# A change to a kernel

A Trainium2 kernel in raw Bass. Each change is traced through the code before it is run; then its result is given, and at the end why.

## The inputs

The reference program's inputs, by name, type and shape:

~~~text
x: float32 [1250, 768]
src: int32 [41250]
dst: int32 [41250]
L0_gnn_W: float32 [768, 768]
L0_gnn_b: float32 [768]
L1_gnn_W1: float32 [768, 1024]
L1_gnn_a_src1: float32 [4, 256]
L1_gnn_a_dst1: float32 [4, 256]
L1_gnn_b1: float32 [1024]
L1_gnn_g1: float32 [1024]
L1_gnn_be1: float32 [1024]
L1_gnn_Wr1: float32 [768, 1024]
L1_gnn_br1: float32 [1024]
L1_gnn_W2: float32 [1024, 768]
L1_gnn_a_src2: float32 [1, 768]
L1_gnn_a_dst2: float32 [1, 768]
L1_gnn_b2: float32 [768]
L1_gnn_g2: float32 [768]
L1_gnn_be2: float32 [768]
L1_gnn_Wr2: float32 [1024, 768]
L1_gnn_br2: float32 [768]
~~~

## The kernel

This version passes the check below. Parts that the changes do not touch are left out, as marked.

~~~python
from contextlib import ExitStack
import concourse.bass as bass
from concourse import mybir
P = 128
N = 1250
T = -(-N // P)
NP = T * P
LAST = N - (T - 1) * P
E = 41250
ET = -(-E // P)
D = 768
KD = D // P
H, HID = 4, 256
HC = H * HID
KH = HC // P
HS = HID + 2
XS = D + 2
WSCALE = 64.0
# ... lines 19 to 22 left out
WD = 16
NB = NP // WD
SUBS = P // WD
# ... lines 26 to 49 left out
C1 = 5
W1C = C1 * P
PSLOTS = 5
ESLOTS = 6
# ... lines 54 to 61 stand in the diff
EARLY = len(NORM_AT)
LAYER2 = ["tr2", "x0", "tr3", "x1", "x2", "tr4", "x3", "tr5", "x4", "tr6", "r0", "x5", "tr7", "r1", "tr8", "x6", "tr9", "x7", "x8", "x9"]
# ... lines 64 to 67 left out
HALVES = T // C1
E2SLOTS, F2SLOTS = 4, 2
AHEAD = 2
# ... lines 71 to 77 stand in the diff
    return banks_read(users[-1] // C1, users[-1] % C1 + 1) if users else 0
def banks_read(ch, n):
    return ch * 2 * C1 + n
# ... lines 81 to 83 left out
KB = 1024
def gnn_program(nc, x, src, dst, W0, b0, W1, a_src1, a_dst1, b1, g1, be1, Wr1, br1,
                W2, a_src2, a_dst2, b2, g2, be2, Wr2, br2, out):
    dt = mybir.dt
    f32, f16, bf16, i32, i16, u16 = dt.float32, dt.float16, dt.bfloat16, dt.int32, dt.int16, dt.uint16
# ... lines 89 to 91 left out
    with ExitStack() as ctx:
        def sem(name):
            return ctx.enter_context(nc.semaphore(name))
        ARENA = 207 * KB
        arena = ctx.enter_context(nc.sbuf_tensor("arena", [P, ARENA // 4], f32))
        psum = ctx.enter_context(nc.psum_tensor("psum", [P, 8 * 512], f32))
        def at(byte, shape, dtype, parts=P):
            n = 1
            for s in shape:
                n *= s
            size = n * bytes_of[dtype]
            assert byte % 4 == 0 and byte + size <= ARENA, (byte, shape)
            v = arena[0:parts, byte // 4:byte // 4 + -(-size // 4)]
            if dtype != f32:
                v = v.bitcast(dtype)
            v = v[:, 0:n]
            if len(shape) == 2:
                v = v.rearrange("p (a b) -> p a b", a=shape[0])
            elif len(shape) == 3:
                v = v.rearrange("p (a b c) -> p a b c", a=shape[0], b=shape[1])
            return v
        pos = 0
        def small(shape, dtype, parts=P):
            nonlocal pos
            v = at(pos, shape, dtype, parts)
            n = 1
            for s in shape:
                n *= s
            pos += -(-n * bytes_of[dtype] // 4) * 4
            return v
        ident = small([P], f32)
# ... lines 123 to 126 left out
        ones_h = small([2], f16)
        half = small([T], f32)
# ... lines 129 to 135 stand in the diff
        stats = small([2, 6], f32)
        mv = small([2], f32)
        veps = small([1], f32)
        rstd = small([1], f32)
# ... lines 140 to 150 left out
        uv = small([8, T], f32)
# ... lines 152 to 161 left out
        par_rows = at(4 * KB, [4, HC], f32)
        CT = at(20 * KB, [T, NP], u16)
        assert T * NP * 2 == 25 * KB
# ... lines 165 to 173 stand in the diff
        assert 4 * ETP + 4 * NB <= 16 * 10 * T + 8 * C1
        RING = G * (T * WD + P) * 2
        ring_key = [at(4 * KB + i * RING, [GP, T * WD, 2], f16) for i in range(KSLOTS)]
# ... lines 177 to 210 left out
        x1t_hi = at(95 * KB, [KD, NP], f16)
        x1t_lo = at(110 * KB, [KD, NP], f16)
# ... lines 213 to 216 left out
        xl = [xl_pairs[h // 2][:, h % 2] for h in range(H)]
        a_junk = at(180 * KB, [8, HID], bf16)
# ... lines 219 to 234 stand in the diff
        w2 = [w2_rows[:, k] for k in range(KH - 1)] + [w2_last]
        assert 45 * KB + (KH - 1) * W2_ROW <= 66 * KB + 64
# ... lines 237 to 271 left out
        p_deg, p_flag = bank(7, 2 * T), psum[0:1, 512 * 7 + 32:512 * 7 + 33]
        p_neg = [psum[:, 512 * i:512 * i + NP // 2].bitcast(f16) for i in (6, 0)]
# ... lines 274 to 279 stand in the diff
        p_row2 = [psum[:, 3072:3072 + W2C], psum[:, 0:W2C]]
# ... lines 281 to 287 stand in the diff
        uv_d = nc.dram_tensor("uv_scratch", [8 * NP], f32).ap()
# ... lines 289 to 303 stand in the diff
            ln2_var ln2_rstd r2_in0 r2_in1 r2_used out_ok out_dma
            par_b0 par_a1s par_a1d par_br1 par_b1 par_g1 par_be1 par_a2s par_a2d par_br2 par_b2 par_g2 par_be2
# ... lines 306 to 310 left out
            def steps_done(new=0):
                nonlocal here
                here += new
                return here + before
# ... lines 315 to 340 left out
        def _(sp):
# ... lines 342 to 348 left out
            def weights(i, ks=None):
                for k in ks if ks is not None else range(W_ROWS[i][1]):
                    q = W_FIRST[i] + k
                    slots = len(W_STAGE[i])
                    before = q - (slots if k >= slots else 6)
                    if before >= 0:
                        sp.wait_ge(S["w_hi"], before + 1)
                        sp.wait_ge(S["w_lo"], before + 1)
                    sp.dma_start(W_STAGE[i][k % slots], W_ROWS[i][0][k * P:(k + 1) * P, :]).then_inc(S[f"w_in{q % 6}"], 16)
# ... lines 358 to 382 left out
            for h in range(3):
                sp.dma_start(as_row[h], everywhere(as_d[h * NP:(h + 1) * NP])).then_inc(S[f"asr{h}"], 16)
            sp.wait_ge(S["w_lo"], W_FIRST[3])
            dot_row(0)
            dot_row(1)
            def rows(c, h):
                sp.wait_ge(S["uv_free"], c * H + h + 1)
# ... lines 390 to 397 stand in the diff
                    sp.wait_ge(S["uv_rows"], 1)
                    sp.dma_start(uv_d.rearrange("(r p) -> r p", p=P), rows_sb).then_inc(S["uv_dram"], 16)
# ... lines 400 to 417 stand in the diff
            residual(1)
# ... lines 419 to 423 left out
            sp.wait_ge(S["w2a_ok"], KH - 1)
            weights(3, [0])
            sp.wait_ge(S["w2a_ok"], KH)
            weights(3, [1])
            for name, row, slot in (("par_br2", br2, 3), ("par_be2", be2, 2)):
                sp.dma_start(par_rows[:, slot, 0:D], everywhere(row)).then_inc(S[name], 16)
            sp.dma_start(r_early, x1_d[0]).then_inc(S["xb_in0"], 16)
            rows(1, 1)
# ... lines 432 to 449 stand in the diff
                sp.wait_ge(S["r2_sb"], t + 1)
                sp.dma_start(r2_d[t], r_early if t < AHEAD_R else r2_st[t % 2]).then_inc(S[f"r2_out{t % 2}"], 16)
# ... lines 452 to 458 stand in the diff
            sp.wait_ge(S["neg_out"], 16)
            sp.wait_ge(S["xl2_done"], T)
            for t in range(T):
                sp.dma_start(neg2[t], neg_d[:, t * NP:(t + 1) * NP]).then_inc(S[f"x_in{t}"], 16)
# ... lines 463 to 476 left out
            for m in range(2):
                cols = slice(m * D // 2, (m + 1) * D // 2)
# ... lines 479 to 482 left out
        def _(pool):
# ... lines 484 to 492 left out
            pool.iota(t_io, [[1, EG * P]], base=0, **loose).then_inc(S["iotas"], 1)
            pool.memset(ident, 0.0).then_inc(S["ident_ok"], 1)
            pool.memset(ident_w, 0.0).then_inc(S["ident_ok"], 1)
            pool.wait_ge(S["ident_ok"], 2)
            for m, shift, width in ((ident, 0, P), (ident_w, SELF, SELF + T * WD)):
                pool.affine_select(out=m, in_=m, compare_op=ALU.not_equal, fill=1.0, base=shift,
                                   pattern=[[-1, width]], channel_multiplier=1).then_inc(S["ident_ok"], 1)
            pool.wait_ge(S["ident_ok"], 4)
            pool.tensor_scalar(less_h, ident_h, -1.0, None, ALU.mult).then_inc(S["iotas"], 1)
# ... lines 502 to 516 stand in the diff
            pool.wait_ge(S["dinv_ok"], 1)
            pool.tensor_tensor(dinv, deg, half, ALU.pow).then_inc(S["dinv_ok"], 1)
            pool.sem_inc(S["gcn_rstd"], 1)
            with pool.Fori(0, T) as t:
# ... lines 521 to 530 stand in the diff
            pool.wait_ge(S["w_lo"], W_FIRST[2])
            for pair in xl_pairs:
# ... lines 533 to 557 stand in the diff
                    pool.memset(xl2_hi[:, :, D:D + 2], 1.0).then_inc(S["xl2_ones"], 1)
            pool.wait_ge(S["h1_ok"], T)
            param("par_g2", g2, 1, D)
            param("par_b2", b2, 0, D)
            pool.sem_inc(S["ln2_rstd"], 1)
            def root(n, js):
                pool.wait_ge(S["ln2_var"], n + 1)
                pool.wait_ge(S["ln2_rstd"], n + 1)
                pool.tensor_tensor(rstd2[:, js], veps2[:, js], half[:, js], ALU.pow).then_inc(S["ln2_rstd"], 1)
# ... lines 567 to 573 left out
        def _(pe):
            pe.wait_ge(S["ident_ok"], 4)
            pe.wait_ge(S["keys_prep"], 2)
            for g in range(EG):
# ... lines 578 to 593 stand in the diff
                    pe.wait_ge(S["h_read"], t - 1)
                else:
                    pe.wait_ge(S["ident_ok"], 4)
# ... lines 597 to 612 left out
            def product(o, lhs, rhs, t, kn, width, ks=None, begun=False):
                for k in ks or range(kn):
                    for n, part in enumerate(lhs):
                        for m, w in enumerate(rhs[:2 - n]):
                            for a in range(0, width, 512):
                                b = min(a + 512, width)
                                ins = pe.matmul(o[:, a:b], part[:, k, ds(t * P, P)], w[:, k, a:b],
                                                start=(not begun and k == 0 and n == 0 and m == 0), stop=(k == kn - 1 and n == 1))
                return ins
            NODE_PARTS = {"hh": (xt_hi, w0_hi), "lh": (xt_lo, w0_hi), "hl": (xt_hi, w0_lo)}
            def node_parts(t, k, names, counted=False):
                for name in names:
                    part, w = NODE_PARTS[name]
# ... lines 626 to 657 left out
            def count_block(b, counted):
# ... lines 659 to 663 left out
                t, row = b // SUBS, b % SUBS * WD
# ... lines 665 to 707 left out
            for q in range(T * KD - HELD, T * KD):
# ... lines 709 to 715 stand in the diff
            with pe.Fori(0, T // 2) as i:
# ... lines 717 to 735 left out
            pe.sem_inc(S["x1t_lo_ok"], 2)
            pe.sem_inc(S["xl_read"], 2)
# ... lines 738 to 743 left out
            for what, t, *k in X1_ORDER:
# ... lines 745 to 757 left out
                elif what == "part":
                    if k[0] == 0:
                        if t == 0:
                            pe.wait_ge(S["gcn_read"], T + 2)
                            pe.wait_ge(S["w_lo"], W_FIRST[2])
                        pe.wait_ge(S["x1t_lo_ok"], t + 3)
                        pe.wait_ge(S["xl_read"], t + 1)
# ... lines 765 to 767 left out
                elif t >= 2:
                    pe.wait_ge(S["x1t_lo_ok"], t + 3)
# ... lines 770 to 792 stand in the diff
                for k in ks:
                    for n, part in enumerate((h1t_hi[t], h1t_lo[t])):
                        for m, w in enumerate(rhs[:2 - n]):
# ... lines 796 to 799 left out
            def xl2_tile(t):
                pe.wait_ge(S["h1t_lo_ok"], t + 1)
                product2(p_x[X2_SLOT[t]], t, W2_WIDE, range(KH), XS).then_inc(S["xl2_done"], 1)
# ... lines 803 to 809 stand in the diff
            def attend1(n):
                ch, k = n // T, n % T
                pe.wait_ge(S["pf_ok"], n + 1)
# ... lines 813 to 820 stand in the diff
            for n in range(H * T):
                attend1(n)
            for n in range(H * T):
# ... lines 824 to 854 left out
            for t in range(AHEAD_R, T):
# ... lines 856 to 861 left out
                elif t in UV2_AT:
                    half = UV2_AT.index(t)
# ... lines 864 to 891 left out
        def _(act):
            def cast(out_, in_, signal, scale=1.0):
                act.activation(out_, in_, ACT.Copy, scale=scale).then_inc(signal, 1)
            def weights(i, ks=None):
                for k in ks if ks is not None else range(W_ROWS[i][1]):
                    q = W_FIRST[i] + k
                    act.wait_ge(S[f"w_in{q % 6}"], 16 * (q // 6 + 1))
                    cast(W_PARTS[i][0][k], W_STAGE[i][k % len(W_STAGE[i])], S["w_hi"], WSCALE)
# ... lines 900 to 927 left out
            for t in range(T):
# ... lines 929 to 931 left out
                act.activation(hs_hi[:, t, :], h_sb[:, t, :], ACT.Copy, scale=dinv[:, t:t + 1]).then_inc(S["hs_hi_ok"], 1)
            act.wait_ge(S["hs_lo_ok"], T)
            weights(1)
            for what, t, *_ in X1_ORDER:
                if what == "tr":
                    act.wait_ge(S["x1_tr"], t + 1)
                    cast(x1t_hi[:, :, t * P:(t + 1) * P], p_tr[t % 2].rearrange("p (k n) -> p k n", k=KD), S["x1t_hi_ok"])
                elif what == "xl":
# ... lines 940 to 958 stand in the diff
                    first = ATT_BANKS[ch][a]
                    act.activation(ssum[:, a:b], p_att[:, first:first + b - a, HID:HID + 1].rearrange("p j n -> p (j n)"), ACT.Copy)
                for j in range(C1):
                    cast(att[ch // H * C1 + j][:, ch % H * HID:(ch % H + 1) * HID], p_att[:, ATT_BANKS[ch][j], 0:HID], S["att_read"])
            def scale(ch):
                act.wait_ge(S["rsum_ok"], ch + 1)
                act.wait_ge(S["att_read"], banks_read(ch, C1))
                for j in range(C1):
                    part = att[ch // H * C1 + j][:, ch % H * HID:(ch % H + 1) * HID]
                    act.activation(part, part, ACT.Copy, scale=rsum[:, j:j + 1]).then_inc(S["att_read"], 1)
            def exps(n):
                ch, k, s = n // T, n % T, n % ESLOTS
                if k == EVICT_AT and ch:
                    evict(ch - 1)
                if k == SCALE_AT and ch:
                    scale(ch - 1)
                act.wait_ge(S["larger_ok"], n + 1)
# ... lines 976 to 982 stand in the diff
                if n in W2_AT:
                    k = W2_AT.index(n)
                    act.wait_ge(S["p_free"], (H + 1 + (k > 2) + (k == KH - 1)) * T)
                    weights(3, [k])
                    if k == KH - 1:
                        act.wait_ge(S["w2a_split"], 2)
# ... lines 989 to 1017 stand in the diff
            act.wait_ge(S["as2_rows"], 1)
            cast(as2_row[:, 0:1024], p_as2[0], S["asr2"])
            cast(as2_row[:, 1024:NP], p_as2[1], S["asr2"])
            def shift_rows(half):
                act.wait_ge(S["uv2_rows"], half + 1)
                for part, row in enumerate((u2_row, v2_row)):
                    cast(row[:, half * W2C:(half + 1) * W2C], p_row2[part], S["uvr2"])
            def exps2(n):
                half, k = n // T, n % T
# ... lines 1027 to 1052 left out
        def _(dve):
            steps_done, enter_loop, leave_loop = step_count()
            def weights(i, ks=None):
                for k in ks if ks is not None else range(W_ROWS[i][1]):
                    q = W_FIRST[i] + k
                    dve.wait_ge(S[f"w_in{q % 6}"], 16 * (q // 6 + 1))
                    dve.wait_ge(S["w_hi"], q + 1)
                    dve.scalar_tensor_tensor(W_PARTS[i][1][k], W_STAGE[i][k % len(W_STAGE[i])], WSCALE, W_PARTS[i][0][k],
                                             ALU.mult, ALU.subtract).then_inc(S["w_lo"], 1)
# ... lines 1062 to 1064 left out
            dve.tensor_reduce(tmm[:, 0, :], dst_f, axis=AX.X, op=ALU.min).then_inc(S["keys_prep"], 1)
            dve.tensor_reduce(tmm[:, 1, :], dst_f, axis=AX.X, op=ALU.max).then_inc(S["keys_prep"], 1)
# ... lines 1067 to 1070 left out
            dve.scalar_tensor_tensor(key_f, hi_i, float(KS), dst_f, ALU.mult, ALU.add).then_inc(S["keys_prep"], 1)
            dve.tensor_copy(lo_f, lo_i).then_inc(S["keys_prep"], 1)
# ... lines 1073 to 1076 left out
            dve.wait_ge(S["iotas"], 1)
# ... lines 1078 to 1084 stand in the diff
            dve.scalar_tensor_tensor(r_b, p_min, thr[:, 1:2], r_a, ALU.is_lt, ALU.mult).then_inc(S["dve"], 1)
            dve.wait_ge(S["dve"], steps_done(1))
            dve.scalar_tensor_tensor(r_c, r_b, -RANGE_BIG, t_io, ALU.mult, ALU.add).then_inc(S["dve"], 1)
            dve.wait_ge(S["dve"], steps_done(1))
            dve.scalar_tensor_tensor(r_d, t_io, 1.0, r_b, ALU.add, ALU.mult).then_inc(S["dve"], 1)
# ... lines 1090 to 1094 left out
            dve.tensor_scalar(span[:, 0:1], span[:, 0:1], RANGE_BIG, None, ALU.add).then_inc(S["dve"], 1)
            dve.wait_ge(S["dve"], steps_done(1))
            dve.tensor_scalar(span[:, 1:2], span[:, 1:2], 1.0, None, ALU.max).then_inc(S["dve"], 1)
            dve.wait_ge(S["dve"], steps_done(1))
# ... lines 1099 to 1110 stand in the diff
            dve.tensor_tensor(groups, end_t, first_t, ALU.subtract).then_inc(S["dve"], 1)
            dve.wait_ge(S["dve"], steps_done(1))
            dve.tensor_scalar(groups, groups, float(G - 1), float(G_INVERSE), ALU.add, ALU.mult).then_inc(S["dve"], 1)
# ... lines 1114 to 1117 left out
            dve.tensor_scalar(g_latest, groups, float(-G), float(ETP), ALU.mult, ALU.add).then_inc(S["dve"], 1)
# ... lines 1119 to 1130 left out
            def xt_low(t):
                dve.wait_ge(S["xt_hi_ok"], t + 1)
                cols = slice(t * P, (t + 1) * P)
# ... lines 1134 to 1153 left out
            def low_counts(t):
                dve.wait_ge(S["blk_free"], (t + 1) * SUBS)
                cols = slice(t * P, (t + 1) * P)
                dve.tensor_tensor(c_lo[:, t], CT[:, :, cols], c_hi[:, :, cols], ALU.subtract).then_inc(S["clo_ok"], 1)
# ... lines 1158 to 1166 left out
                    dve.tensor_scalar(key_s[(t + 1) % 2], key_s[t % 2], float(-P), None, ALU.add).then_inc(S["key_shift"], 1)
# ... lines 1168 to 1173 left out
            dve.wait_ge(S["deg_done"], T)
            dve.tensor_copy(deg_hi, p_deg[:, 0:T]).then_inc(S["dve"], 1)
            dve.wait_ge(S["dve"], steps_done(1))
            dve.tensor_tensor(deg, p_deg[:, T:2 * T], deg_hi, ALU.add).then_inc(S["dinv_ok"], 1)
            dve.wait_ge(S["dinv_ok"], 1)
            dve.tensor_scalar(zz[:, 0, :], deg, float(F16_EXACT), None, ALU.is_gt).then_inc(S["dve"], 1)
# ... lines 1180 to 1186 stand in the diff
                dve.scalar_tensor_tensor(hs_lo[:, t, :], h_sb[:, t, :], dinv[:, t:t + 1], hs_hi[:, t, :],
                                         ALU.mult, ALU.subtract).then_inc(S["hs_lo_ok"], 1)
            def moments(y, width, signal):
# ... lines 1190 to 1193 left out
                dve.bn_aggr(mv, stats.rearrange("p a b -> p (a b)")).then_inc(S["dve"], 1)
# ... lines 1195 to 1218 left out
                dve.tensor_scalar(neg[:, t, :], p_neg[t % 2], 0.0, NEG_BIG, ALU.is_equal, ALU.mult).then_inc(S["neg_ok"], 1)
# ... lines 1220 to 1235 left out
            def xl_evict(t):
                for i, pair in enumerate(xl_pairs):
                    cols = slice(2 * i * HID, 2 * (i + 1) * HID)
# ... lines 1239 to 1241 left out
            for what, t, *_ in X1_ORDER:
# ... lines 1243 to 1246 left out
                elif what == "xl":
# ... lines 1248 to 1254 left out
                    weights(2, WR1_AT.get(t, ()))
            dve.wait_ge(S["dve"], steps_done())
            dve.tensor_scalar(asd, asd_w, 1 / WSCALE, None, ALU.mult).then_inc(S["as_ok"], 1)
# ... lines 1258 to 1265 stand in the diff
                dve.wait_ge(S[f"w2a_in{k % 2}"], 16 * (k // 2 + 1))
# ... lines 1267 to 1308 left out
            def xl2_low(t):
                p = p_x[X2_SLOT[t]]
                dve.wait_ge(S["xl2_hi_ok"], t + 1)
                dve.tensor_scalar(asd[:, 0:2, t:t + 1].rearrange("p j a -> p (j a)"), p[:, D:XS], 1 / WSCALE, None, ALU.mult).then_inc(S["dve"], 1)
                steps_done(1)
                dve.scalar_tensor_tensor(xl2_lo[:, t, 0:D], p[:, 0:D], 1 / WSCALE, xl2_hi[:, t, 0:D],
                                         ALU.mult, ALU.subtract).then_inc(S["xl2_lo_ok"], 1)
# ... lines 1316 to 1320 left out
            def larger(n):
                ch, k, s = n // T, n % T, n % ESLOTS
# ... lines 1323 to 1331 left out
            def make_weights(n):
                ch, k, s = n // T, n % T, n % ESLOTS
# ... lines 1334 to 1340 left out
                dve.scalar_tensor_tensor(pf[n % PSLOTS], ee[s], 1.0, CT[:, k, ds(ch // H * W1C, W1C)],
                                         ALU.min, ALU.mult).then_inc(S["pf_ok"], 1)
            def norm_start(t):
# ... lines 1344 to 1362 stand in the diff
            for n in range(H * T):
                if n in DOT_AT:
# ... lines 1365 to 1375 stand in the diff
                    norm_start(NORM_AT[n])
                make_weights(H * T + n)
                if n in NORM_AT:
                    norm_end(NORM_AT[n])
            def xb_sum(t):
                xb = r_early if t < AHEAD_R else xb_ld[t % 2]
                dve.wait_ge(S[f"xb_in{t % 2}"], 16 * (t // 2 + 1))
                dve.tensor_tensor(xb, xb, par_rows[:, 3, 0:D], ALU.add).then_inc(S["dve"], 1)
                dve.wait_ge(S["dve"], steps_done(1))
            def r2_evict(t):
                dve.wait_ge(S["r2_done"], t + 1)
                if t >= 2:
# ... lines 1388 to 1437 stand in the diff
            xb_sum(2)
            xl2_low(9)
# ... lines 1440 to 1462 left out
            for n in range(HALVES * T):
                half, k, e = n // T, n % T, ee1[n % E2SLOTS]
# ... lines 1465 to 1491 left out
            def finish(first, end, n, read):
# ... lines 1493 to 1537 left out
                for j in js:
                    for m in range(2 if end == T else 1):
                        cols = slice(m * D // 2, (m + 1) * D // 2) if end == T else slice(0, D)
# ... lines 1541 to 1565 left out
~~~

## The check

Each version is built for the chip and then run in the instruction-level simulator with its race detector on. The run must end, and the outputs must be finite and agree with the reference within bounds. A version can fail by a data race, a semaphore race, a deadlock, NaN or inf, wrong values, a read of memory that it has not written, or a refusal by the build. The simulator fills memory that was never written with NaN and refuses most reads of bytes that still belong to an earlier tile.

## Change 1, to the kernel above

~~~diff
--- before.py
+++ after.py
@@ -54,8 +54,10 @@
 LEAD = 2
 EVICT_AT, SUMS_AT, SCALE_AT = 4, 5, 8
 NORM_AT = {9: 0, 18: 1}
-TR_AT = {11: 0, 20: 1}
-H1_AT = {19: 0, 29: 1}
+Z_AT = {13: 0, 22: 1}
+TR_AT = {12: 0, 21: 1}
+RELU_AT = {20: 0, 29: 1}
+H1_AT = {22: 0, 31: 1}
 W2_AT = (21, 23, 25, 28, 31, 33, 35, 38)
 DOT_AT = {12: 4, 20: 5, 28: 6, 36: 7}
 EARLY_DOTS = KH - len(DOT_AT)
@@ -71,7 +73,8 @@
 PAIRS = 3
 LAST_CUT = D + 1 - 512
 R2_AFTER = {1: 5, 4: 6, 7: 7, 10: 8, 13: 9}
-ATT_BANKS = [[(ch * C1 + j) % 8 for j in range(C1)] for ch in range(H)]
+R1_CUTS = (0, 512, 1024, N)
+ATT_BANKS = [[(5 + ch * C1 + j) % 8 for j in range(C1)] for ch in range(H)]
 ATT_BANKS += [[(4 + ch * C1 + j) % 6 for j in range(C1)] for ch in range(H)]
 def bank_reader(ch, j):
     users = [c * C1 + i for c in range(ch) for i in range(C1) if ATT_BANKS[c][i] == ATT_BANKS[ch][j]]
@@ -129,7 +132,6 @@
         flag_i = small([1], i32)
         over = small([1], f32)
         ones_f = small([1], f32)
-        not_first = small([1], f32)
         deg = small([T], f32)
         deg_hi = small([T], f32)
         dinv = small([T], f32)
@@ -165,9 +167,10 @@
         assert 4 * ETP <= 16 * 10 * T and pos >= late_pos + 16 * 10 * T
         less_h = at(125 * KB, [P], f16)
         tmm = at(125 * KB + 256, [2, EG], f32)
-        ones_row = at(206 * KB + 768, [P], f16, 2)
-        br1_parts = at(154 * KB, [HC], f16, 2)
-        br1_less = at(184 * KB, [HC // 2], f32, 2)
+        par_lines = at(154 * KB, [P], f32, 3 * KH)
+        par_cols = at(206 * KB + 768, [3 * KH], f32)
+        ln_scale = at(206 * KB + 768 + 96, [T], f32)
+        ln_bias = at(206 * KB + 768 + 96 + 4 * T, [T], f32)
         lo_s = at(late_pos, [2 * ETP], i16)
         key_s = [at(204 * KB + 4 * ETP * i, [2 * ETP], i16) for i in range(2)]
         packed = at(late_pos + 4 * ETP, [NB], i32, 1)
@@ -219,16 +222,16 @@
         wr1_hi = at(126 * KB, [KD, HC], f16)
         wr1_lo = at(138 * KB, [KD, HC], f16)
         wstr1 = [at(150 * KB, [HC], f32), at(65 * KB + 256, [HC], f32)]
-        as_row = [at(b * KB, [NP], f32) for b in (156, 161, 180)]
+        as_row = [at(b * KB, [NP], f32) for b in (156, 161, 181)]
         junk = [at(166 * KB + 2560 * i, [NP], bf16) for i in range(2)]
-        r_st = [at(172 * KB, [HC], f32), at(176 * KB, [HC], f32)]
+        r_st = [at(171 * KB, [N], f32), at(176 * KB, [N], f32)]
         pf = [at(66 * KB + 64 + 2560 * i, [W1C], f32) for i in range(PSLOTS)]
         ee = [at(79 * KB + 2560 * i, [W1C], f32) for i in range(ESLOTS)]
         att = [at((b + 4 * j) * KB, [HC], f32) for b in (95, 126) for j in range(C1)]
-        r_ld = [at(115 * KB, [HC], f32), at(119 * KB, [HC], f32)]
+        r_ld = [at(115 * KB, [KH, P], f32), at(119 * KB, [KH, P], f32)]
         h1t_hi = [at((b + 2 * j) * KB, [KH, P], f16) for b in (146, 95) for j in range(C1)]
         h1t_lo = [at((b + 2 * j) * KB, [KH, P], f16) for b in (156, 105) for j in range(C1)]
-        uv_row = [[at(b * KB + 2560 * i, [W1C], f32) for i in range(2)] for b in (180, 166)]
+        uv_row = [[at(b * KB + 2560 * i, [W1C], f32) for i in range(2)] for b in (181, 166)]
         W2_ROW = 2 * 2 * XS
         w2_rows = at(45 * KB, [KH - 1, 2, XS], f16)
         w2_last = at(186 * KB, [2, XS], f16)
@@ -274,6 +277,8 @@
         p_out = [psum[:, 1024 * i:1024 * i + D] for i in range(2)]
         p_tr = [psum[:, 3072:3072 + D], psum[:, 0:D]]
         p_rows = bank(1, P, 80)
+        p_cols = psum[:, 512 + P:512 + P + 3 * KH]
+        p_r1 = [[psum[:, 512 * b:512 * b + 512] for b in banks] for banks in ((6, 7, 0), (2, 3, 4))]
         p_x = [psum[:, 1024 + 1024 * i:2048 + 1024 * i] for i in range(2)]
         p_att = psum.rearrange("p (b n) -> p b n", b=8)
         p_h = psum[:, 512 * 6:512 * 8]
@@ -281,7 +286,7 @@
         p_as2 = [psum[:, 3072:4096], psum[:, 0:NP - 1024]]
         p_att2 = [psum[:, 2048 * i:2048 * i + 2048].rearrange("p (j n) -> p j n", j=C2) for i in range(2)]
         x1_d = nc.dram_tensor("x1_scratch", [T, P, D], f32).ap()
-        r1_d = nc.dram_tensor("r1_scratch", [T, P, HC], f32).ap()
+        r1_d = nc.dram_tensor("r1_scratch", [KH, P, N], f32).ap()
         r2_d = nc.dram_tensor("r2_scratch", [T, P, D], f32).ap()
         neg_d = nc.dram_tensor("neg_scratch", [P, T * NP], bf16).ap()
         as_d = nc.dram_tensor("as_scratch", [8 * NP], f32).ap()
@@ -289,15 +294,15 @@
         def everywhere(row):
             return row.rearrange("(a n) -> a n", a=1).to_broadcast([P, row.shape[0]])
         S = {n: sem(n) for n in """
-            pads src_in dst_in iotas ident_ok keys_prep keys_tr tile_rows ranges_f ranges_t ranges_i key_shift
+            pads src_in dst_in iotas ident_ok keys_prep set_up ranges_f ranges_i key_shift
             keys_ready0 keys_ready1 keys_ready2 keys_ready3 keys_free0 keys_free1 keys_free2 keys_free3 blk_done blk_free
             x_in0 x_in1 x_in2 x_in3 x_in4 x_in5 x_in6 x_in7 x_in8 x_in9 x_tr xt_hi_ok xt_lo_ok h_done h_read hs_hi_ok hs_lo_ok
-            w_in0 w_in1 w_in2 w_in3 w_in4 w_in5 w_hi w_lo clo_ok deg_done dinv_ok over_ok flag_done flag_ok
+            w_in0 w_in1 w_in2 w_in3 w_in4 w_in5 w_hi w_lo clo_ok deg_done dinv_ok over_ok flag_done
             neg_tr neg_ok gcn_done gcn_read gcn_var gcn_rstd x1_ok x1_out
             x1_tr x1t_hi_ok x1t_lo_ok as_ok as_tr as_rows as_dram asr0 asr1 max_ok
             xl_done xl_read xl_ones r1_done r1_read br1_ok r1_out0 r1_out1 neg_out
             uv_free uv_ok uv_tr uv_rows uv_dram uvr0 uvr1 ex_ok larger_ok pf_ok p_free rsum_ok att_read
-            ln_var ln_rstd h1_ok h1_tr h1t_hi_ok h1t_lo_ok r_in0 r_in1
+            ln_var ln_rstd ln_ready h1_ok h1_tr relu_ok h1_sum h1t_hi_ok h1t_lo_ok r_in0 r_in1
             w2a_in0 w2a_in1 w2a_ok w2a_split w2x_ok as2_ok as2_rows asr2
             xl2_done xl2_hi_ok xl2_lo_ok xl2_ones r2_done r2_sb r2_out0 r2_out1 xb_in0 xb_in1
             uv2_ok uv2_rows uvr2 ex2_ok g2_ok pf2_ok ph2_ok pl2_ok att2_done att2_read
@@ -390,8 +395,8 @@
                 for part in range(2):
                     sp.dma_start(uv_row[h % 2][part],
                                  everywhere(uv_d[(part * H + h) * NP + c * W1C:(part * H + h) * NP + (c + 1) * W1C])).then_inc(S[f"uvr{h % 2}"], 16)
-            for t in range(T):
-                if t == T - 2:
+            for t in range(KH):
+                if t == KH - 2:
                     sp.wait_ge(S["uv_ok"], 1)
                     dot_row(2)
                     dot_row(3)
@@ -400,18 +405,18 @@
                     sp.wait_ge(S["uv_dram"], 16)
                     rows(0, 0)
                     rows(0, 1)
-                if t == T // 2:
+                if t == KH // 2:
                     sp.wait_ge(S["max_ok"], 1)
                     sp.dma_start(as_row[0], everywhere(as_d[3 * NP:4 * NP])).then_inc(S["asr0"], 16)
                 sp.wait_ge(S["r1_read"], t + 1)
                 sp.dma_start(r1_d[t], r_st[t % 2]).then_inc(S[f"r1_out{t % 2}"], 16)
-            sp.wait_ge(S["r1_out0"], 16 * (T // 2))
-            sp.wait_ge(S["r1_out1"], 16 * (T // 2))
-            sp.wait_ge(S["uv_ok"], 1)
+            sp.wait_ge(S["r1_out0"], 16 * (KH // 2))
+            sp.wait_ge(S["r1_out1"], 16 * (KH // 2))
             def residual(t):
                 if t >= 2:
-                    sp.wait_ge(S["h1_ok"], t - 1)
-                sp.dma_start(r_ld[t % 2], r1_d[t]).then_inc(S[f"r_in{t % 2}"], 16)
+                    sp.wait_ge(S["h1_sum"], t - 1)
+                nodes = min(P, N - t * P)
+                sp.dma_start(r_ld[t % 2][:, :, 0:nodes], r1_d[:, :, t * P:t * P + nodes].rearrange("c p n -> p c n")).then_inc(S[f"r_in{t % 2}"], 16)
             dot_row(4)
             dot_row(5)
             residual(0)
@@ -432,18 +437,18 @@
             rows(1, 2)
             weights(3, [2])
             rows(1, 3)
+            weights(3, range(3, KH))
             residual(2)
             residual(3)
-            weights(3, range(3, KH))
             sp.wait_ge(S["larger_ok"], 2 * H * T)
             weights(4, [0, 1])
             residual(4)
             weights(4, [2, 3])
             residual(5)
+            weights(4, [4, 5])
             residual(6)
-            weights(4, [4, 5])
+            weights(4, [6, 7])
             residual(7)
-            weights(4, [6, 7])
             residual(8)
             residual(9)
             def r2_store(t):
@@ -452,7 +457,7 @@
             r2_store(0)
             sp.wait_ge(S["r2_out0"], 16)
             sp.dma_start(r_early, x1_d[1]).then_inc(S["xb_in1"], 16)
-            sp.wait_ge(S["h1_tr"], T)
+            sp.wait_ge(S["h1t_lo_ok"], C1 + 2)
             for t in (2, 3):
                 sp.dma_start(xb_ld[t % 2], x1_d[t]).then_inc(S[f"xb_in{t % 2}"], 16)
             r2_store(1)
@@ -502,15 +507,12 @@
             pool.memset(ones_h, 1.0).then_inc(S["iotas"], 1)
             pool.memset(ones_f, 1.0).then_inc(S["iotas"], 1)
             pool.memset(x_sb[:, T - 1, :], 0.0).then_inc(S["pads"], 1)
-            pool.memset(ones_row, 1.0).then_inc(S["br1_ok"], 1)
-            pool.tensor_scalar(not_first, ident[:, 0:1], -1.0, None, ALU.add).then_inc(S["br1_ok"], 1)
             pool.memset(half, -0.5).then_inc(S["half_ok"], 1)
             def param(name, row, slot, n=HC):
                 pool.dma_start(par_rows[:, slot, 0:n], everywhere(row)).then_inc(S[name], 16)
             flat = "h c -> (h c)"
             pool.wait_ge(S["blk_done"], NB)
             param("par_b0", b0, 2, D)
-            param("par_br1", br1, 3)
             param("par_a1s", a_src1.rearrange(flat), 0)
             param("par_a1d", a_dst1.rearrange(flat), 1)
             pool.wait_ge(S["half_ok"], 1)
@@ -521,10 +523,6 @@
                 pool.wait_ge(S["gcn_var"], t + 1)
                 pool.wait_ge(S["gcn_rstd"], t + 1)
                 pool.tensor_tensor(rstd, veps, half[:, 0:1], ALU.pow).then_inc(S["gcn_rstd"], 1)
-            pool.wait_ge(S["par_br1"], 16)
-            pool.wait_ge(S["br1_ok"], 2)
-            pool.tensor_scalar(par_rows[0:2, 3, :], par_rows[0:2, 3, :], WSCALE, None, ALU.mult).then_inc(S["br1_ok"], 1)
-            pool.wait_ge(S["br1_ok"], 3)
             pool.wait_ge(S["x1_ok"], T)
             param("par_b1", b1, 2)
             pool.wait_ge(S["neg_tr"], T)
@@ -533,25 +531,16 @@
                 pool.memset(pair[:, :, :, HID:HID + 2], 1.0).then_inc(S["xl_ones"], 1)
             pool.wait_ge(S["x1_tr"], T)
             pool.wait_ge(S["x1_out"], 16 * T)
-            pool.tensor_copy(br1_parts, par_rows[0:2, 3, :]).then_inc(S["br1_ok"], 1)
-            pool.wait_ge(S["br1_ok"], 4)
-            for i in range(2):
-                cols = slice(i * HC // 2, (i + 1) * HC // 2)
-                pool.tensor_scalar(br1_less, br1_parts[:, cols], not_first[0:2], None, ALU.mult).then_inc(S["br1_ok"], 1)
-                pool.wait_ge(S["br1_ok"], 5 + 2 * i)
-                pool.tensor_tensor(br1_parts[:, cols], br1_less, par_rows[0:2, 3, cols], ALU.add).then_inc(S["br1_ok"], 1)
-                pool.wait_ge(S["br1_ok"], 6 + 2 * i)
+            for i, (name, row) in enumerate((("par_br1", br1), ("par_g1", g1), ("par_be1", be1))):
+                pool.dma_start(par_lines[i * KH:(i + 1) * KH], row.rearrange("(c p) -> c p", p=P)).then_inc(S[name], 16)
             param("par_a2s", a_src2.rearrange(flat), 3, D)
             pool.wait_ge(S["xl_read"], T + 2)
             param("par_a2d", a_dst2.rearrange(flat), 2, D)
-            pool.wait_ge(S["as_rows"], 1)
-            param("par_g1", g1, 1)
-            param("par_be1", be1, 0)
             pool.sem_inc(S["ln_rstd"], 1)
             for t in range(T):
                 pool.wait_ge(S["ln_var"], t + 1)
                 pool.wait_ge(S["ln_rstd"], t + 1)
-                pool.tensor_tensor(rstd, veps, half[:, 0:1], ALU.pow).then_inc(S["ln_rstd"], 1)
+                pool.tensor_tensor(ln_scale[:, t:t + 1], veps, half[:, 0:1], ALU.pow).then_inc(S["ln_rstd"], 1)
                 if t == EARLY:
                     pool.wait_ge(S["p_free"], 2 * H * T)
                     pool.wait_ge(S["w_lo"], W_FIRST[4])
@@ -578,16 +567,16 @@
                 for m, o in enumerate((p_min, p_max)):
                     last = pe.matmul(o[:, g * P:(g + 1) * P], tmm[:, m, g:g + 1].to_broadcast([P, NB]), ident,
                                      start=True, stop=True)
-            last.then_inc(S["tile_rows"], 1)
+            last.then_inc(S["set_up"], 1)
             pe.wait_ge(S["keys_prep"], 4)
             for g in range(EG):
                 pe.transpose(p_key[:, g * P:(g + 1) * P], key_f[:, g, :], ident)
                 last = pe.transpose(p_lo3[:, g * P:(g + 1) * P], lo_f[:, g, :], ident)
-            last.then_inc(S["keys_tr"], 1)
+            last.then_inc(S["set_up"], 1)
             pe.wait_ge(S["ranges_f"], 1)
             for c in range(2):
                 last = pe.matmul(p_rng[:, c * NB:(c + 1) * NB], span[:, c:c + 1], ident[0:NB, 0:NB], start=True, stop=True)
-            last.then_inc(S["ranges_t"], 1)
+            last.then_inc(S["set_up"], 1)
             def transposes(t):
                 pe.wait_ge(S[f"x_in{t}"], 16)
                 if t >= 2:
@@ -709,7 +698,7 @@
                 project_nodes(q // KD, q % KD)
             pe.wait_ge(S["over_ok"], 1)
             pe.matmul(p_flag, over, ones_f, start=True, stop=True).then_inc(S["flag_done"], 1)
-            pe.wait_ge(S["flag_ok"], 1)
+            pe.wait_ge(S["over_ok"], 2)
             big = pe.alloc_register("big_counts")
             pe.reg_load(big, flag_i[0:1, 0:1])
             pe.sem_inc(S["gcn_read"], 2)
@@ -770,23 +759,31 @@
                     pe.wait_ge(S["xl_read"], t + 1)
                     product(p_x[t % 2], (x1t_hi, x1t_lo), (w1_hi, w1_lo), t, KD, HC).then_inc(S["xl_done"], 1)
             pe.wait_ge(S["w_lo"], W_FIRST[3])
-            pe.wait_ge(S["br1_ok"], 8)
-            for t in range(T):
-                o = p_x[t % 2]
-                if t < 2:
-                    pe.wait_ge(S["xl_read"], T + 1 + t)
-                else:
-                    pe.wait_ge(S["r1_read"], t - 1)
-                for a in (0, 512):
-                    pe.matmul(o[:, a:a + 512], ones_row, br1_parts[:, a:a + 512], start=True, stop=False)
-                product(o, (x1t_hi, x1t_lo), (wr1_hi, wr1_lo), t, KD, HC, range(KD // 2), True)
-                if t == 0:
+            pe.wait_ge(S["neg_ok"], T)
+            pe.wait_ge(S["x1t_lo_ok"], T + 2)
+            def r1_rows(c, ks):
+                for k in ks:
+                    for w, part in ((wr1_hi, x1t_hi), (wr1_hi, x1t_lo), (wr1_lo, x1t_hi)):
+                        for o, a, b in zip(p_r1[c % 2], R1_CUTS, R1_CUTS[1:]):
+                            last = pe.matmul(o[:, 0:b - a], w[:, k, c * P:(c + 1) * P], part[:, k, a:b],
+                                             start=(k == 0 and w is wr1_hi and part is x1t_hi), stop=(k == KD - 1 and w is wr1_lo))
+                return last
+            for c in range(KH):
+                if c == 1:
+                    pe.wait_ge(S["xl_read"], T + 2)
+                elif c >= 2:
+                    pe.wait_ge(S["r1_read"], c - 1)
+                if c == KH - 1:
+                    pe.wait_ge(S["uv_ok"], 1)
+                    pe.transpose(p_rows, uv.rearrange("p a t -> p (a t)"), ident).then_inc(S["uv_tr"], 1)
+                r1_rows(c, range(KD // 2))
+                if c == 0:
                     pe.wait_ge(S["as_ok"], 1)
                     pe.transpose(p_rows, asd.rearrange("p a t -> p (a t)"), ident).then_inc(S["as_tr"], 1)
-                elif t == T - 2:
-                    pe.wait_ge(S["uv_ok"], 1)
-                    pe.transpose(p_rows, uv.rearrange("p a t -> p (a t)"), ident).then_inc(S["uv_tr"], 1)
-                product(o, (x1t_hi, x1t_lo), (wr1_hi, wr1_lo), t, KD, HC, range(KD // 2, KD), True).then_inc(S["r1_done"], 1)
+                    for name in ("par_br1", "par_g1", "par_be1"):
+                        pe.wait_ge(S[name], 16)
+                    pe.transpose(p_cols, par_lines, ident[0:3 * KH, 0:3 * KH]).then_inc(S["as_tr"], 1)
+                r1_rows(c, range(KD // 2, KD)).then_inc(S["r1_done"], 1)
             pe.wait_ge(S["uv_rows"], 1)
             pe.wait_ge(S["xl_ones"], 2)
             def product2(o, t, rhs, ks=range(KH), width=D):
@@ -803,7 +800,7 @@
             def h1_transposes(t):
                 pe.wait_ge(S["h1_ok"], t + 1)
                 if t:
-                    pe.wait_ge(S["h1t_lo_ok"], t)
+                    pe.wait_ge(S["relu_ok"], t)
                 for k in range(KH):
                     last = pe.transpose(p_h[:, k * P:(k + 1) * P], att[t][:, k * P:(k + 1) * P], ident)
                 last.then_inc(S["h1_tr"], 1)
@@ -813,8 +810,10 @@
                 for j in range(C1):
                     if k == 0 and bank_reader(ch, j):
                         pe.wait_ge(S["att_read"], bank_reader(ch, j))
-                    elif ch == 0 and k == 0 and j in (2, 4):
-                        pe.wait_ge(S["r1_read"], T - 2 + j // 2)
+                    elif ch == 0 and k == 0 and j == 1:
+                        pe.wait_ge(S["r1_read"], KH - 1)
+                    if ch == 1 and k == 0 and j == 0:
+                        pe.wait_ge(S["r1_read"], KH)
                     last = pe.matmul(p_att[:, ATT_BANKS[ch][j], 0:HID + 1], pf[n % PSLOTS][:, j * P:(j + 1) * P],
                                      xl[ch % H][:, k, 0:HID + 1], start=(k == 0), stop=(k == T - 1))
                 last.then_inc(S["p_free"], 1)
@@ -940,19 +939,33 @@
                     weights(2, WR1_AT.get(t, ()))
             act.sem_inc(S["uv_free"], 2)
             def r1_evict(t):
+                if t == 0:
+                    act.wait_ge(S["br1_ok"], 1)
                 act.wait_ge(S["r1_done"], t + 1)
                 if t >= 2:
                     act.wait_ge(S[f"r1_out{t % 2}"], 16 * (t // 2))
-                cast(r_st[t % 2], p_x[t % 2], S["r1_read"], 1 / WSCALE)
+                for o, a, b in zip(p_r1[t % 2], R1_CUTS, R1_CUTS[1:]):
+                    last = act.activation(r_st[t % 2][:, a:b], o[:, 0:b - a], ACT.Identity, bias=par_cols[:, t:t + 1], scale=1 / WSCALE)
+                last.then_inc(S["r1_read"], 1)
             act.wait_ge(S["xl_done"], T)
-            for t in range(T - 1):
+            for t in range(KH - 1):
                 r1_evict(t)
             def xl2_high(t):
                 act.wait_ge(S["xl2_done"], t + 1)
                 cast(xl2_hi[:, t, 0:D], p_x[X2_SLOT[t]][:, 0:D], S["xl2_hi_ok"], 1 / WSCALE)
+            def normalise(t):
+                act.wait_ge(S["ln_ready"], t + 1)
+                act.activation(att[t], att[t], ACT.Identity, bias=ln_bias[:, t:t + 1], scale=ln_scale[:, t:t + 1]).then_inc(S["h1_ok"], 1)
+            def relu(t):
+                act.wait_ge(S["h1_tr"], t + 1)
+                for k in range(KH):
+                    cols = slice(k * P, (k + 1) * P)
+                    last = act.activation(att[t][:, cols], p_h[:, cols], ACT.Relu, bias=par_cols[:, 2 * KH + k:2 * KH + k + 1],
+                                          scale=par_cols[:, KH + k:KH + k + 1])
+                last.then_inc(S["relu_ok"], 1)
             def h1_high(t):
-                act.wait_ge(S["h1_tr"], t + 1)
-                cast(h1t_hi[t], p_h.rearrange("p (k n) -> p k n", k=KH), S["h1t_hi_ok"])
+                act.wait_ge(S["h1_sum"], t + 1)
+                cast(h1t_hi[t], att[t].rearrange("p (k n) -> p k n", k=KH), S["h1t_hi_ok"])
             def evict(ch):
                 act.wait_ge(S["p_free"], (ch + 1) * T)
                 for a, b in bank_runs(ch):
@@ -976,7 +989,7 @@
                 act.activation(ee[s], ee[s], ACT.Exp, bias=as_s[:, ch % H, k:k + 1]).then_inc(S["ex_ok"], 1)
             for n in range(LEAD):
                 exps(n)
-            r1_evict(T - 1)
+            r1_evict(KH - 1)
             for n in range(LEAD, H * T):
                 exps(n)
             for n in range(H * T):
@@ -989,29 +1002,49 @@
                         for m, part in enumerate((w2a_hi, w2a_lo)):
                             cast(w2_rows[:, :, m, D:XS], part[:, 0:KH - 1, :], S["w2x_ok"])
                             cast(w2_last[:, m, D:XS], part[:, KH - 1, :], S["w2x_ok"])
+                if n in Z_AT:
+                    normalise(Z_AT[n])
+                if n in RELU_AT:
+                    relu(RELU_AT[n])
                 if n in H1_AT:
                     h1_high(H1_AT[n])
                 exps(H * T + n)
+            normalise(2)
             evict(2 * H - 1)
+            scale(2 * H - 1)
+            relu(2)
+            normalise(3)
+            weights(4, [0, 1])
             h1_high(2)
-            scale(2 * H - 1)
-            weights(4, [0, 1])
             xl2_high(0)
+            relu(3)
+            normalise(4)
             h1_high(3)
             weights(4, [2, 3])
             xl2_high(1)
+            normalise(5)
+            xl2_high(2)
+            relu(4)
+            h1_high(4)
             weights(4, [4, 5])
-            xl2_high(2)
-            h1_high(4)
+            normalise(6)
+            xl2_high(3)
+            relu(5)
+            h1_high(5)
             weights(4, [6, 7])
-            xl2_high(3)
-            h1_high(5)
             xl2_high(4)
+            relu(6)
+            normalise(7)
             h1_high(6)
             xl2_high(5)
+            relu(7)
+            normalise(8)
             h1_high(7)
+            relu(8)
+            normalise(9)
             h1_high(8)
             xl2_high(6)
+            relu(9)
             h1_high(9)
             for t in range(7, T):
                 xl2_high(t)
@@ -1078,7 +1111,7 @@
             for j in range(1, SUBS):
                 dve.tensor_scalar(key_io[j], key_io[0], float(j * WD), None, ALU.add).then_inc(S["dve"], 1)
             steps_done(SUBS - 1)
-            dve.wait_ge(S["tile_rows"], 1)
+            dve.wait_ge(S["set_up"], 1)
             dve.wait_ge(S["iotas"], IOTAS)
             dve.tensor_scalar(r_a, p_max, thr[:, 0:1], None, ALU.is_ge).then_inc(S["dve"], 1)
             dve.wait_ge(S["dve"], steps_done(1))
@@ -1099,12 +1132,12 @@
             dve.tensor_scalar(endm1, span[:, 1:2], -1.0, None, ALU.add).then_inc(S["dve"], 1)
             dve.wait_ge(S["dve"], steps_done(1))
             dve.tensor_tensor(span[:, 0:1], span[:, 0:1], endm1, ALU.min).then_inc(S["ranges_f"], 1)
-            dve.wait_ge(S["keys_tr"], 1)
+            dve.wait_ge(S["set_up"], 2)
             for shift in range(2):
                 dve.tensor_copy(key_s[0][:, shift * ETP:(shift + 1) * ETP], p_key[:, shift:shift + ETP]).then_inc(S["dve"], 1)
                 dve.tensor_copy(lo_s[:, shift * ETP:(shift + 1) * ETP], p_lo3[:, shift:shift + ETP]).then_inc(S["dve"], 1)
             steps_done(4)
-            dve.wait_ge(S["ranges_t"], 1)
+            dve.wait_ge(S["set_up"], 3)
             dve.tensor_copy(range_t, p_rng).then_inc(S["dve"], 1)
             dve.wait_ge(S["dve"], steps_done(1))
             first_t, end_t = range_t[:, 0:NB], range_t[:, NB:2 * NB]
@@ -1180,7 +1213,7 @@
             dve.wait_ge(S["dve"], steps_done(1))
             dve.tensor_reduce(over, zz[:, 0, :], axis=AX.X, op=ALU.max).then_inc(S["over_ok"], 1)
             dve.wait_ge(S["flag_done"], 1)
-            dve.tensor_copy(flag_i[0:1], p_flag).then_inc(S["flag_ok"], 1)
+            dve.tensor_copy(flag_i[0:1], p_flag).then_inc(S["over_ok"], 1)
             dve.wait_ge(S["dinv_ok"], 2)
             for t in range(T):
                 dve.wait_ge(S["hs_hi_ok"], t + 1)
@@ -1258,8 +1291,9 @@
             dve.wait_ge(S["as_ok"], 1)
             dve.tensor_scalar(as_s, asd[:, 0:H, :], SLOPE, None, ALU.mult).then_inc(S["dve"], 1)
             dve.wait_ge(S["dve"], steps_done(1))
-            dve.wait_ge(S["as_tr"], 1)
+            dve.wait_ge(S["as_tr"], 2)
             dve.tensor_copy(rows_sb, p_rows).then_inc(S["as_rows"], 1)
+            dve.tensor_copy(par_cols, p_cols).then_inc(S["br1_ok"], 1)
             dve.tensor_scalar(asd[:, 0:H, :], asd[:, 0:H, :], 1 - SLOPE, None, ALU.mult).then_inc(S["dve"], 1)
             dve.wait_ge(S["dve"], steps_done(1))
             def w2_dot(k):
@@ -1344,19 +1378,17 @@
                 y = att[t]
                 dve.wait_ge(S["att_read"], banks_read(t // C1 * H + H - 1, C1 + t % C1 + 1))
                 moments(y, HC, S["ln_var"])
-                dve.scalar_tensor_tensor(y, y, mv[:, 0:1], par_rows[:, 1, :], ALU.subtract, ALU.mult).then_inc(S["dve"], 1)
-                steps_done(1)
             def norm_end(t):
-                y = att[t]
                 dve.wait_ge(S["ln_rstd"], t + 2)
-                dve.wait_ge(S["dve"], steps_done())
-                dve.scalar_tensor_tensor(y, y, rstd, par_rows[:, 0, :], ALU.mult, ALU.add).then_inc(S["dve"], 1)
-                dve.wait_ge(S["dve"], steps_done(1))
+                dve.scalar_tensor_tensor(ln_bias[:, t:t + 1], mv[:, 0:1], -1.0, ln_scale[:, t:t + 1], ALU.mult, ALU.mult).then_inc(S["ln_ready"], 1)
+            def h1_sum(t):
+                dve.wait_ge(S["relu_ok"], t + 1)
                 dve.wait_ge(S[f"r_in{t % 2}"], (t // 2 + 1) * 16)
-                dve.scalar_tensor_tensor(y, y, 0.0, r_ld[t % 2], ALU.max, ALU.add).then_inc(S["h1_ok"], 1)
+                y = att[t].rearrange("p (k n) -> p k n", k=KH)
+                dve.tensor_tensor(y, y, r_ld[t % 2], ALU.add).then_inc(S["h1_sum"], 1)
             def h1_low(t):
                 dve.wait_ge(S["h1t_hi_ok"], t + 1)
-                dve.tensor_tensor(h1t_lo[t], p_h.rearrange("p (k n) -> p k n", k=KH), h1t_hi[t], ALU.subtract).then_inc(S["h1t_lo_ok"], 1)
+                dve.tensor_tensor(h1t_lo[t], att[t].rearrange("p (k n) -> p k n", k=KH), h1t_hi[t], ALU.subtract).then_inc(S["h1t_lo_ok"], 1)
             dve.wait_ge(S["neg_out"], 16)
             for n in range(LEAD):
                 larger(n)
@@ -1365,11 +1397,11 @@
                     w2_dot(DOT_AT[n])
                 make_weights(n)
             w2_dots_split()
-            dve.wait_ge(S["par_g1"], 16)
-            dve.wait_ge(S["par_be1"], 16)
             for n in range(H * T):
                 if n - 1 in W2_AT:
                     weights(3, [W2_AT.index(n - 1)])
+                if n in RELU_AT:
+                    h1_sum(RELU_AT[n])
                 if n in H1_AT:
                     h1_low(H1_AT[n])
                 if n in NORM_AT:
@@ -1388,50 +1420,53 @@
                     dve.wait_ge(S[f"r2_out{t % 2}"], 16 * (t // 2))
                 to, xb = (r_early, r_early) if t < AHEAD_R else (r2_st[t % 2], xb_ld[t % 2])
                 dve.scalar_tensor_tensor(to, p_x[R2_SLOT[t]][:, 0:D], 1 / WSCALE, xb, ALU.mult, ALU.add).then_inc(S["r2_sb"], 1)
-            norm_start(2)
-            norm_end(2)
+            def norm(t):
+                norm_start(t)
+                norm_end(t)
+            norm(2)
             sums(2 * H - 1)
-            norm_start(3)
+            norm(3)
+            h1_sum(2)
+            norm(4)
+            weights(4, [0, 1])
             h1_low(2)
-            norm_end(3)
-            weights(4, [0, 1])
-            norm_start(4)
             xl2_low(0)
+            h1_sum(3)
+            norm(5)
             h1_low(3)
-            norm_end(4)
             weights(4, [2, 3])
-            norm_start(5)
             xl2_low(1)
-            norm_end(5)
+            xl2_low(2)
+            h1_sum(4)
+            norm(6)
+            h1_low(4)
             weights(4, [4, 5])
-            xl2_low(2)
-            h1_low(4)
-            norm_start(6)
+            xl2_low(3)
+            h1_sum(5)
+            norm(7)
+            h1_low(5)
             weights(4, [6, 7])
-            norm_end(6)
-            xl2_low(3)
-            h1_low(5)
+            xl2_low(4)
             dve.wait_ge(S["par_br2"], 16)
             dve.wait_ge(S["par_be2"], 16)
             dve.tensor_tensor(par_rows[:, 3, 0:D], par_rows[:, 3, 0:D], par_rows[:, 2, 0:D], ALU.add).then_inc(S["dve"], 1)
             steps_done(1)
-            norm_start(7)
-            xl2_low(4)
-            norm_end(7)
+            h1_sum(6)
             h1_low(6)
+            norm(8)
             dve.wait_ge(S["dve"], steps_done())
             xb_sum(0)
-            norm_start(8)
             r2_evict(0)
-            norm_end(8)
             xl2_low(5)
+            h1_sum(7)
             h1_low(7)
-            norm_start(9)
+            norm(9)
+            h1_sum(8)
             xb_sum(1)
-            norm_end(9)
+            h1_low(8)
             r2_evict(1)
-            h1_low(8)
             xl2_low(6)
+            h1_sum(9)
             h1_low(9)
             xl2_low(7)
             xl2_low(8)
~~~

### Trace

1. Diff in order.
- Constants: Z_AT, TR_AT, RELU_AT, H1_AT, R1_CUTS, ATT_BANKS of the first four chunks.
- Memory: not_first, ones_row and br1 buffers go; par_lines (154 KB), par_cols, ln_scale and ln_bias (206 KB + 768) come; as_row[2], r_st, r_ld and uv_row[0] change; p_cols (bank 1) and p_r1 (6,7,0 / 2,3,4) come; r1_d becomes [KH, P, N].
- Semaphores: tile_rows, keys_tr, ranges_t, flag_ok out; set_up, ln_ready, relu_ok, h1_sum in.
- SP: r1 store loop, residual loads, weight order, xb_ld wait.
- Pool: br1 preparation goes; parameter lines; ln_scale columns.
- PE: r1 computed transposed, p_cols transpose, new attend1 waits.
- ACT: r1_evict with bias, normalise, relu, new tail. DVE: norm, h1_sum, h1_low, new tail.

2. Bytes. par_cols is 24*4 = 96 bytes; ln_scale and ln_bias are 40 each, ending at 206 KB + 944, under 207 KB. r_st[0] covers 171 KB to 171 KB + 5000, and junk ends exactly at 171 KB. r_st[1] ends at 176 KB + 5000 < 181 KB, where as_row[2] and uv_row[0] start; both end at 186 KB, where w2_last starts. r_st[1] overlaps a_junk (180 to 184 KB). Can a late a_junk write meet r1_evict(1)? ACT first waits `br1_ok` 1, which DVE gives after `as_ok`, when the layer-1 dots are done; as_row[2] formerly replaced a_junk there too. No conflict shows.

3. Merged semaphores. set_up is incremented three times, all by PE; DVE waits 1, 2, 3. over_ok rises to 1, then DVE waits flag_done and raises it to 2; PE waits each. The increments are ordered. as_tr reaches 2 by PE alone, and the count of names is unchanged (four out, four in).

4. Parameter lines. Pool loads br1, g1, be1 into partitions 0-7, 8-15, 16-23 of par_lines, each on its own semaphore; PE waits for all three, then transposes [24,128] into bank 1 columns 128-151. DVE waits as_tr 2, copies p_rows, then par_cols. Thus column t is br1, KH+k is g1, 2*KH+k is be1, as r1_evict and relu use them. The later uv transpose into bank 1 at c=7 follows r1_read >= 6, hence br1_ok and both DVE reads: no bank-1 collision.

5. r1 on PE. Widths 512, 512, 226 fit one bank each; `start` is true only for k=0 hi/hi in each bank. The Trainium skill's PSUM page says `first_mm` clears its whole bank and quadrants; every group has its own bank, so the partial sums survive. c=0 uses banks 6,7,0 after neg_ok T and x1t_lo_ok T+2; c=1 uses 2,3,4 after xl_read T+2; c>=2 waits r1_read c-1, the evict of c-2. Values: psum/64 + br1, right because only the weights carry WSCALE.

6. r1 store loop. r1_evict(2) waits r1_out0 16, r1_evict(6) waits 48 (stores 0, 2, 4), r1_evict(7) waits r1_out1 48. Does SP at t=6, waiting for uv_rows, lock against PE, whose uv transpose comes at c=7? PE there needs r1_read 6 and uv_ok 1, which SP has already passed, and evict(5) needs stores 1 and 3, already issued. It moves on. The evict of c=7 sits after two exps, which do not need attend1 progress.

7. Attention banks. ch0 is 5,6,7,0,1. Bank 5 was p_x[1], freed before c=1; j=1 waits r1_read 7, which frees 6,7,0; bank 1 is covered by uv_rows. ch1 is 2,3,4,5,6: j=0 waits r1_read 8 before any write, covering 2,3,4. ch3 is 4,5,6,7,0, and p_h (banks 6,7) is written only after h1_ok 1, given by ACT at n=13, after evict(3) at n=4.

8. Norm data. norm_end reads mv without its old dve wait. Is mv landed? It waits ln_rstd t+2, which Pool gives after ln_var, itself raised by moments once veps is computed from mv; the printed part of moments hides that wait, but the order is carried by ln_var. veps is rewritten only after that same wait. normalise waits ln_ready, so ln_scale, ln_bias and the reads of att[t] are complete.

9. In-place att. PE transposes after h1_ok; relu writes att[t] after h1_tr; h1_sum waits relu_ok and r_in; h1_high waits h1_sum; h1_low waits h1t_hi_ok. The next transposes wait relu_ok t, the last p_h reader. The VectorE page warns that same-engine reads after writes need a semaphore: h1_low reads what h1_sum wrote, but h1t_hi_ok follows h1_sum through ACT.

10. Overlays. h1t_hi[5..9] lies at 95-105 KB over att[0..2], h1t_lo[5..9] at 105-115 KB over att[2..4]. h1_high(5) waits h1_sum 6, which DVE issues after h1_low(0..4). h1_low(5) waits h1t_hi_ok 6, which follows that h1_sum through ACT. Closed.

11. Residual. r_ld[p,k,n] takes r1_d[k,p,tP+n], matching att[t] after relu. For t=9 only 98 nodes load; columns 98-127 keep tile 7's finite values, written bytes for padding nodes. Reload waits h1_sum t-1, the reader of two tiles before.

12. Loop schedule. PE at n=12 waits ACT normalise(0) at 13, which needs DVE norm_end at 9 and exps that run two ahead; pf slots of 5 and ee slots of 6 leave room. relu at 20 needs the transposes of 12; DVE h1_sum at 20 needs relu at 20; h1_high at 22 needs it; h1_low at 22 follows. At 21 PE waits ACT 22, while weights(3,[0]) needs only p_free 50. At 31 weights needs p_free 60, given before. SP issues all `W2` rows before residual(2), so no cycle.

13. Tail. ACT relu(2) needs tr2; DVE norm(3) needs Pool past p_free 80; normalise(3) precedes tr3. Then xl2_high(2) needs x2 (h1_low(2), xl2_low(0) earlier), relu(4) needs tr4 and normalise(4). weights 2,3 follow residual(4), which needs h1_sum 3; weights 4,5 follow residual(5) (h1_sum 4); weights 6,7 follow residual(6) (h1_sum 5). Each is met earlier on DVE. Late: norm(9) precedes h1_sum(8), normalise(9) follows relu(8), tr9 follows x6. xb_sum(1) needs residual(9), released by h1_sum 8. No cycle appears.

14. The xb_ld wait becomes h1t_lo_ok 7, tiles 0-6 finished. Its address is left out, as are the LAYER2 waits; the printed lines show no clash.

15. Weighed: no fault is found. The riskiest new access is the in-place relu and sum on att[t] with h1_low reading it afterward, closed by `dve.wait_ge(S["h1t_hi_ok"], t + 1)`. Remaining doubt is in unseen tenants of moved bytes. The forecast is a pass.

Verdict before the run: it passes the check (chance of passing: 80 in 100).

### Result

The version failed with a semaphore race.

~~~text
SemaphoreRace: DVE (I-11329) waits for semaphore $218 xb_in1 >= 16, which can be met by SP (I-280) (incremented it to 16) and also by SP (I-283) (incremented it to 32): on hardware the wait may pass after either.
~~~

## Trying a fix

The message is about `xb_in1`: DVE waits in `xb_sum(1)` for 16. SP I-280 loads `x1_d[1]` into `r_early` and brings it to 16; SP I-283 loads `x1_d[3]` into `xb_ld[1]` and brings it to 32. Their completions are unordered, so the second may satisfy the wait while `r_early` is still incomplete. Before the change SP waited for `h1_tr` T. The last transposes needed the tenth `h1_ok`, which DVE gave after `xb_sum(1)`. The changed line waits for `h1t_lo_ok` C1 + 2 = 7, that is `h1_low(6)`, ahead of `xb_sum(1)`. One repair is to put I-283 after DVE's wait. `h1_low(8)` follows `xb_sum(1)` and raises `h1t_lo_ok` to 9 = C1 + 4, so the same line can supply it. `xb_in0` needs no mending: `r2_store(0)` waits for `r2_sb` 1, given after `xb_sum(0)`.

~~~diff
--- before.py
+++ after.py
@@ -458,5 +458,5 @@
             sp.wait_ge(S["r2_out0"], 16)
             sp.dma_start(r_early, x1_d[1]).then_inc(S["xb_in1"], 16)
-            sp.wait_ge(S["h1t_lo_ok"], C1 + 2)
+            sp.wait_ge(S["h1t_lo_ok"], C1 + 4)
             for t in (2, 3):
                 sp.dma_start(xb_ld[t % 2], x1_d[t]).then_inc(S[f"xb_in{t % 2}"], 16)
~~~

SP can issue the `x1_d[3]` load only after `h1_low(8)`, hence after DVE's wait for 16. No deadlock shows: `h1_low(8)` needs `residual(8)`, issued earlier on SP, and `xb_sum(2)`, the first user of the delayed loads, comes later on DVE. A higher count also frees more tiles before `xb_ld` is written. What remains is the address of `xb_ld` and other left-out lines, where a second fault could have been hidden. Chance of passing: 84 in 100.

The patched version passed the check.

The run confirms that the ninth `h1t_lo_ok` orders the `x1_d[3]` load after DVE's wait; the patched version was not run on a chip. The patch cures the fault. The `x1_d[2]` load stands behind the same wait, though `xb_in0` did not need it. `r2_store(1)` stands there too, but it waits for `r2_sb` 2, which DVE gives only after `h1_low(8)` in any case. A wait on SP for `xb_in1` 16 before the loop could order the increments too, but no run tested that.

## Why change 1 failed

A wait for at least a count is safe from an uncounted increment that is ordered after the wait, or after the increments that the wait counted. Here neither held. The Trainium skill's DMA page gives the hardware side: two DMAs in flight on one semaphore can fill the count by early engine completions before the first has landed. On a chip DVE could read stale parts of `r_early`. Before the change the `h1_tr` wait gave that order.

The trace in hindsight. Step 14 went wrong. It noted that the wait "becomes h1t_lo_ok 7, tiles 0-6 finished", then treated the change as a question of memory overlap and closed with "the printed lines show no clash". It did not ask what else the removed `h1_tr` wait ordered, and did not list the increments of `xb_in1` against their waits.

The printed code was enough. `xb_sum` waits for `16 * (t // 2 + 1)`, which is 16 for t = 1 and 32 for t = 3. In the new DVE tail `h1_low(7)`, `norm(9)` and `h1_sum(8)` still stand between `h1_low(6)` and `xb_sum(1)`.

Step 13 did look at `xb_sum(1)`, but for a cycle. Step 3 checked shared increments for the merged names and `as_tr` alone. Step 15 then put the remaining doubt on unseen tenants of moved bytes, which was not where the fault lay.

To carry over. When a change replaces the wait in front of a DMA that reuses a completion semaphore, and a consumer waits for the previous DMA's count without the new one's, check that the new threshold is reached only after that consumer has passed its own wait, or that the new DMA is issued after the previous one's full count. Recheck this against the consumer engine's reordered issue list.
